# A change to a kernel

A Trainium2 kernel in Tile. Each change is traced through the code before it is run; then its result is given, and at the end why.

## The inputs

From the reference program:

~~~python
kernel_name = 'mk_adj_seq_d2_adj_256_3fcf72'
def setup_inputs(seed: int = 0):
    np.random.seed(seed)
    _w = jnp.asarray
    def _rec_inputs():
        import jax
        import jax.numpy as jnp
        _gk = jax.random.key(seed)
        x = -0.0002928 + 1 * jax.random.normal(jax.random.fold_in(_gk, 1), (16, 1024, 256), jnp.float32)
        _w = (1.0 + jnp.arange(1024, dtype=jnp.float32)) ** -0.5
        _w = _w / _w.mean()
        _pij = jnp.clip(0.0078125 * _w[:, None] * _w[None, :], 0.0, 1.0)
        _a = jax.random.uniform(jax.random.fold_in(_gk, 2), (1024, 1024)) < _pij
        _a = jnp.logical_or(_a, jnp.swapaxes(_a, -1, -2))
        _a = jnp.logical_or(_a, jnp.eye(1024, dtype=bool))
        _af = _a.astype(jnp.float32)
        _af = _af * jax.random.uniform(jax.random.fold_in(_gk, 3), (1024, 1024), jnp.float32, 0.05, 5.41998)
        adj = _af
        return x, adj
    x, adj = _rec_inputs()
    def _L0_gnn_setup():
        import jax, jax.numpy as jnp
        import numpy as np
        B, N, D_IN, D_OUT = (4, 4096, 256, 256)
        key = jax.random.key(seed)
        k1, k2, k3, k4, k5 = jax.random.split(key, 5)
        return {'data': jax.random.normal(k1, (B, N, D_IN), dtype=jnp.float32), 'bias1': jax.random.normal(k2, (N, N), dtype=jnp.float32), 'W1': jax.random.normal(k3, (D_OUT, D_IN), dtype=jnp.float32) * (1.0 / np.sqrt(D_IN)), 'W2': jax.random.normal(k4, (D_OUT,), dtype=jnp.float32) * (1.0 / np.sqrt(D_OUT)), 'b2': jax.random.normal(k5, (1,), dtype=jnp.float32) * 0.01, 'bias2': jnp.zeros((D_OUT,), dtype=jnp.float32)}
    _L0_gnn_all = _L0_gnn_setup()
    _L0_gnn_in = {k: v for k, v in _L0_gnn_all.items() if k in ('W1', 'W2', 'b2', 'bias2', )}
    del _L0_gnn_all
    def _L1_gnn_setup():
        import jax, jax.numpy as jnp
        import numpy as np
        B, C, D = (16, 128, 256)
        key = jax.random.key(seed)
        ks = jax.random.split(key, 12)
        s = 0.05
        return {'h_t': jax.random.normal(ks[0], (B, C, D), jnp.float32), 'A_a': jax.random.normal(ks[1], (C, C), jnp.float32) * s, 'A_m': jax.random.normal(ks[2], (C, C), jnp.float32) * s, 'W1': jax.random.normal(ks[3], (2 * D, D), jnp.float32) * s, 'b1': jax.random.normal(ks[4], (D,), jnp.float32) * s, 'W2': jax.random.normal(ks[5], (D, 1), jnp.float32) * s, 'b2': jax.random.normal(ks[6], (1,), jnp.float32) * s, 'Wa': jax.random.normal(ks[7], (D, D), jnp.float32) * s, 'ba': jax.random.normal(ks[8], (D,), jnp.float32) * s, 'Wm': jax.random.normal(ks[9], (D, D), jnp.float32) * s, 'bm': jax.random.normal(ks[10], (D,), jnp.float32) * s, 'beta1': jnp.float32(1.0), 'beta2': jnp.float32(1.0), 'beta3': jnp.float32(1.0)}
    _L1_gnn_all = _L1_gnn_setup()
    _L1_gnn_in = {k: v for k, v in _L1_gnn_all.items() if k in ('W1', 'b1', 'W2', 'b2', 'Wa', 'ba', 'Wm', 'bm', 'beta1', 'beta2', 'beta3', )}
    del _L1_gnn_all
    return {
        "x": x,
        "adj": adj,
        "L0_gnn_W1": _L0_gnn_in["W1"],
        "L0_gnn_W2": _L0_gnn_in["W2"],
        "L0_gnn_b2": _L0_gnn_in["b2"],
        "L0_gnn_bias2": _L0_gnn_in["bias2"],
        "L1_gnn_W1": _L1_gnn_in["W1"],
        "L1_gnn_b1": _L1_gnn_in["b1"],
        "L1_gnn_W2": _L1_gnn_in["W2"],
        "L1_gnn_b2": _L1_gnn_in["b2"],
        "L1_gnn_Wa": _L1_gnn_in["Wa"],
        "L1_gnn_ba": _L1_gnn_in["ba"],
        "L1_gnn_Wm": _L1_gnn_in["Wm"],
        "L1_gnn_bm": _L1_gnn_in["bm"],
        "L1_gnn_beta1": _L1_gnn_in["beta1"],
        "L1_gnn_beta2": _L1_gnn_in["beta2"],
        "L1_gnn_beta3": _L1_gnn_in["beta3"],
    }
~~~

## The kernel

This version passes the check below. Parts that the changes do not touch are left out, as marked.

~~~python
from contextlib import ExitStack
import concourse.bass as bass
import concourse.tile as tile
from concourse import mybir
from concourse.masks import make_identity
from concourse._compat import with_exitstack
F32 = mybir.dt.float32
AF = mybir.ActivationFunctionType
ALU = mybir.AluOpType
AX = mybir.AxisListType
PSUM = bass.MemoryType.PSUM
P = 128
BANK = 512
GRP = 32
# ... lines 15 to 21 stand in the diff
WIDTHS = (8,) * 13 + (7, 6, 5, 4, 3, 3, 2, 1)
TILES = len(WIDTHS)
SLOTS = [(t, s) for t, width in enumerate(WIDTHS) for s in range(width)]
# ... lines 25 to 31 stand in the diff
def dense_layers(
    ctx: ExitStack,
    tc: tile.TileContext,
# ... lines 35 to 38 left out
    g0_b2: bass.AP,
    g0_bias2: bass.AP,
# ... lines 41 to 52 left out
):
    nc = tc.nc
    B, N, D = x.shape
    C = N // P
    H = D // P
    V = N // BANK
    const = ctx.enter_context(tc.tile_pool(name="const", bufs=1))
    xpool = ctx.enter_context(tc.tile_pool(name="xpool", bufs=1))
    ppool = ctx.enter_context(tc.tile_pool(name="ppool", bufs=4, space=PSUM))
    ident = const.tile([P, P], F32, name="ident")
# ... lines 63 to 71 left out
    def rows(src, name):
        t = const.tile([P, src.shape[0]], F32, name=name)
        nc.gpsimd.dma_start(out=t, in_=src.partition_broadcast(P))
        return t
    w2_bc = rows(g0_W2, "w2_bc")
    b2_0 = rows(g0_b2, "b2_0")
    bias2_bc = rows(g0_bias2, "bias2_bc")
# ... lines 79 to 82 left out
    wuv = const.tile([P, 2 * H, D], F32, name="wuv")
    nc.sync.dma_start(out=wuv, in_=g1_W1.rearrange("(h p) k -> p h k", p=P))
    wa = const.tile([P, H, D], F32, name="wa")
    nc.sync.dma_start(out=wa, in_=g1_Wa.rearrange("(h p) e -> p h e", p=P))
    wm = const.tile([P, H, D], F32, name="wm")
# ... lines 88 to 95 left out
    b2_1 = rows(g1_b2, "b2_1")
    be1 = rows(beta1, "be1")
    be2 = rows(beta2, "be2")
    be3 = rows(beta3, "be3")
    bz = rows(g1_ba, "ba_bc")
    bm_bc = rows(g1_bm, "bm_bc")
# ... lines 102 to 105 left out
    w1T = const.tile([P, H, D], F32, name="w1T")
    for i in range(H):
        pt = ppool.tile([P, BANK], F32, tag="ps", name="pt")
# ... lines 109 to 111 left out
    work = ctx.enter_context(tc.tile_pool(name="work", bufs=1))
# ... lines 113 to 120 left out
    def transposed(src, name, tag):
        t = work.tile([P, H, N], F32, name=name, tag=tag)
        per = BANK // P
        for h in range(H):
            for g in range(C // per):
                pt = ppool.tile([P, BANK], F32, tag="ps", name="pt")
# ... lines 127 to 134 left out
    def batch(b, following):
        xT = transposed(x_sb, "xT", "t0")
# ... lines 137 to 141 left out
        feats = work.tile([P, C, D], F32, name="feats", tag="t2")
        f1 = work.tile([P, C], F32, name="f1")
        for c in range(C):
            pf = ppool.tile([P, BANK], F32, tag="ps", name="pf")
# ... lines 146 to 159 left out
        frow = work.tile([P, N], F32, name="frow")
        per = BANK // P
        for g in range(V):
            pr = ppool.tile([P, BANK], F32, tag="ps", name="pr")
# ... lines 164 to 171 left out
        for c in range(C):
# ... lines 173 to 183 left out
            for g in range(V):
                pt = ppool.tile([P, BANK], F32, tag="ps", name="pt")
# ... lines 186 to 199 left out
        hT = transposed(hn, "hT", "t0")
        pu = work.tile([P, H, N], F32, name="pu")
        pw = work.tile([P, H, N], F32, name="pw")
# ... lines 203 to 219 left out
        mT = work.tile([P, H, N], F32, name="mT")
# ... lines 221 to 300 left out
        self.now = 0.0
    def at(self, time, emit):
        self.entries.append((time, len(self.entries), emit))
    def matmuls(self, columns, emit):
        self.at(self.now, emit)
        self.now += columns * 4 / 2400
        return self.now
# ... lines 308 to 333 left out
):
    nc = tc.nc
    B, N, D = x.shape
    C = N // P
    H = D // P
    NG = B // G
    I32 = mybir.dt.int32
    const = ctx.enter_context(tc.tile_pool(name="const", bufs=1))
    dram = ctx.enter_context(tc.tile_pool(name="dram", bufs=1, space=bass.MemoryType.DRAM))
    p1 = ctx.enter_context(tc.tile_pool(name="p1", bufs=4, space=PSUM))
    p2 = ctx.enter_context(tc.tile_pool(name="p2", bufs=2, space=PSUM))
    ctx.enter_context(tc.manual_schedule())
    ident = const.tile([P, P], F32, name="ident")
    make_identity(nc, ident)
    adj_sb = const.tile([P, C, N], F32, name="adj_sb")
    adj_view = adj.rearrange("(c p) n -> p c n", p=P)
# ... lines 350 to 356 stand in the diff
    keep = list_stack.enter_context(tc.tile_pool(name="lists", bufs=1, side="right"))
# ... lines 358 to 364 stand in the diff
    def rows(src, name, pool=const):
# ... lines 366 to 377 stand in the diff
    nc.scalar.dma_start(out=b1_k, in_=g1_b1.rearrange("(h p) -> p h", p=P))
    uv_in = keep.tile([P, 2, H, D], F32, name="uv_in")
    for i in range(2):
        nc.scalar.dma_start(
            out=uv_in[:, i],
# ... lines 383 to 412 stand in the diff
            nc.tensor.transpose(pt[:, o * P : (o + 1) * P], w1_in[:, o, i * P : (i + 1) * P], ident)
        nc.vector.tensor_copy(w1T[:, i, :D], pt[:, :D])
# ... lines 415 to 428 stand in the diff
        out=upper,
        in_=upper,
# ... lines 431 to 436 left out
    ones = const.tile([P, P], F32, name="ones")
    nc.gpsimd.memset(ones, 1.0)
# ... lines 439 to 460 stand in the diff
        nc.vector.tensor_tensor(total, signs[:, H : H + 1], signs[:, H + 1 : H + 2], ALU.add)
        nc.vector.tensor_scalar(many[:, 0:1], total, float(HALF - 1), None, ALU.is_gt)
        nc.vector.tensor_scalar(many[:, 1:2], total, float(D - HALF), None, ALU.is_lt)
        below = keep.tile([P, H], F32, name="below")
        nc.vector.tensor_tensor(below, number, rank, ALU.subtract)
        nc.vector.tensor_scalar(below, below, float(HALF), None, ALU.add)
        place = keep.tile([P, H], F32, name="place")
# ... lines 468 to 475 stand in the diff
                across,
                place[:, h : h + 1],
                w2_k[:, h : h + 1],
                ALU.is_equal,
                ALU.mult,
            )
            nc.vector.tensor_scalar(
                to_place[:, 1, h, :], to_place[:, 0, h, :], -1.0, None, ALU.mult
# ... lines 484 to 511 stand in the diff
                pw[:, :R],
                lhsT=b1_rep[:, k, :],
                rhs=to_place[:, 0, k, :],
# ... lines 515 to 517 left out
        nc.vector.tensor_copy(bu, pw[:, :R])
        nc.vector.memset(bu[:, HALF - 1 : HALF], -BIG)
    table_d = dram.tile([TILES * P, W + 1], F32, name="table_d")
    sa_d = [dram.tile([N * N, G], F32, name=f"sa_d{i}") for i in range(NG)]
# ... lines 522 to 525 left out
    hT_d = {b: dram.tile([P, H * N], F32, name=f"hT_d{b}") for b in LATER}
# ... lines 527 to 537 left out
    def edges():
# ... lines 539 to 550 left out
        at = keep.tile([P, lists, most], I32, name="at")
        recs = [keep.tile([P, r, W + 1], F32, name=f"rec{n}") for n, r in enumerate(ROUNDS)]
        def prepare():
# ... lines 554 to 556 left out
            for q in range(SEGS):
                part = slice(q * HUB, (q + 1) * HUB)
                nc.gpsimd.iota(
                    rev_h[part],
                    [[-P, C], [-1, HUB]],
                    base=N - HUB * q,
# ... lines 563 to 569 stand in the diff
            for to, pattern, first in (
                (rev, [[-1, N]], N),
# ... lines 572 to 574 left out
            ):
                nc.gpsimd.iota(
                    to,
                    pattern,
                    base=first,
# ... lines 580 to 596 left out
        def counted(n):
            seen = keys.tile([P, N], F32, name="key", tag="key")
            src = hub if n == 0 else adj_sb[:, n - 1, :]
# ... lines 600 to 610 left out
        def placed():
            small = [P, lists, most]
            wide = [P, W - 1, lists]
# ... lines 614 to 619 left out
            nc.vector.tensor_reduce(full, reach, AX.X, ALU.add)
            rest = keep.tile([P, lists], F32, name="rest")
            nc.vector.scalar_tensor_tensor(rest, full, -float(W), count, ALU.mult, ALU.add)
            nc.vector.tensor_tensor(
                pieces[:, 1:, :],
                rest.unsqueeze(1).to_broadcast(wide),
                kinds.unsqueeze(2).to_broadcast(wide),
                ALU.is_equal,
# ... lines 628 to 636 stand in the diff
            while s < K:
                wider = keep.tile([P, K], F32, name=f"total{s}")
                nc.vector.tensor_copy(wider[:, :s], total[:, :s])
                nc.vector.tensor_tensor(
                    wider[:, s:], total[:, s:], total[:, : K - s], ALU.add
                )
                total, s = wider, 2 * s
            begin = keep.tile([P, W, lists], F32, name="begin")
            start = begin.rearrange("p k l -> p (k l)")
# ... lines 646 to 649 left out
            end = keep.tile([P, lists], F32, name="end")
# ... lines 651 to 662 left out
            nc.vector.tensor_tensor(where, where, whole, ALU.add)
            nc.vector.tensor_scalar(at, where, skip, None, ALU.add)
            over = keep.tile([P, lists], F32, name="over")
            nc.vector.tensor_tensor(over, count, listable, ALU.is_gt)
            more = keep.tile([P, W], F32, name="more")
            nc.vector.tensor_tensor(
                more, total.rearrange("p (k l) -> p k l", l=lists)[:, :, lists - 1], room, ALU.is_gt
            )
            worst = keep.tile([P, 3], F32, name="worst")
            nc.vector.tensor_reduce(worst[:, 0:1], over, AX.X, ALU.max)
# ... lines 673 to 681 stand in the diff
            if n == 0:
                key = key[:, : N // SEGS]
                nc.vector.scalar_tensor_tensor(key, hub, 0.0, rev_h, ALU.not_equal, ALU.mult)
            else:
                nc.vector.scalar_tensor_tensor(
                    key, adj_sb[:, n - 1, :], 0.0, rev, ALU.not_equal, ALU.mult
# ... lines 688 to 709 left out
        def decode():
# ... lines 711 to 718 left out
            nc.vector.scalar_tensor_tensor(
                flat,
                tab[:, :, W].unsqueeze(2).to_broadcast([P, TILES, W]),
                float(N),
                v,
                ALU.mult,
                ALU.add,
            )
            none = keep.tile([P, TILES, W], F32, name="none")
            nc.vector.tensor_scalar(none, key, 0.0, float(2 * N * N), ALU.is_equal, ALU.mult)
# ... lines 729 to 738 stand in the diff
            for r in range(ROUNDS[n]):
                time += 4.4
# ... lines 741 to 747 stand in the diff
        for q in range(C):
            nc.tensor.transpose(
                pt[:, q * P : (q + 1) * P], held[b][:, q, h * P : (h + 1) * P], ident
            )
    def keep_turned(b, h):
        if h == 0:
            st["xT"] = work.tile([P, H, N], F32, name="xT")
            nc.scalar.copy(st["xT"][:, h, :], st.pop(("turn", b, h)))
        else:
            nc.vector.tensor_copy(st["xT"][:, h, :], st.pop(("turn", b, h)))
    def add_bias(b):
        nc.vector.tensor_tensor(
            held[b], held[b], bias2_bc.unsqueeze(1).to_broadcast([P, C, D]), ALU.add
# ... lines 761 to 781 stand in the diff
            c = 2 * c2 + i
            for h in range(H):
                nc.tensor.matmul(
                    pf[:, i, : D + 1],
                    lhsT=st["xT"][:, h, c * P : (c + 1) * P],
                    rhs=w1T[:, h, :],
                    start=(h == 0),
                    stop=(h == H - 1),
                )
# ... lines 791 to 803 stand in the diff
            nc.scalar.activation(
                feats[:, c, :D], pf[:, i, :D], AF.Copy, scale=feats[:, c, D : D + 1]
            )
        if c2 == C // 2 - 1:
            nc.vector.tensor_tensor(f_most, f_most, f99, ALU.max)
            nc.vector.tensor_tensor(f_least, f_least, f99, ALU.min)
# ... lines 810 to 816 stand in the diff
        top = st["top", b, c] = two.tile([P, 1], F32, name="top")
        nc.vector.tensor_tensor_reduce(
            e, e, adj_sb[:, c, :], -1.0, BIG, ALU.add, ALU.min, accum_out=top
        )
    def exponentials(b, c):
        e = st["e", b, c]
        nc.scalar.activation(e, e, AF.Exp, bias=st.pop(("top", b, c)), scale=-1.0)
    def turn_e(b, c):
        e = st.pop(("e", b, c))
        pt = st["pt", b, c] = p2.tile([P, 2 * BANK], F32, tag="p2", name="pt2")
# ... lines 827 to 842 left out
    def keep_h(b, c):
# ... lines 844 to 847 left out
        nc.vector.scalar_tensor_tensor(hn, pv[:, :D], inv, hn, ALU.mult, ALU.add)
    def turn_h(b, i):
        ph = st["ph"] = p1.tile([P, H, 2 * P], F32, tag="p1", name="ph")
        for h in range(H):
            for k in range(2):
                nc.tensor.transpose(
                    ph[:, h, k * P : (k + 1) * P],
                    held[b][:, 2 * i + k, h * P : (h + 1) * P],
                    ident,
                )
# ... lines 858 to 864 stand in the diff
        pp = st["pp", side, k] = p1.tile([P, BANK], F32, tag="p1", name=f"pp{side}")
        for h in range(H):
            nc.tensor.matmul(
                pp[:, :R],
                lhsT=st["hTi", b, i][:, h, k * P : (k + 1) * P],
                rhs=wuv[:, side, h, :],
                start=(h == 0),
                stop=(h == H - 1),
            )
    def keep_end(b, i, side, k):
        if k == 0:
            st["end", side] = two.tile([P, 2, R], F32, name=f"end{side}")
        e, pp = st["end", side], st.pop(("pp", side, k))
        if side == 0:
            nc.vector.tensor_tensor(e[:, k, :], pp[:, :R], bu, ALU.add)
        else:
            nc.scalar.copy(e[:, k, :], pp[:, :R])
        if k == 1:
            g, j = divmod(b, G)
            rows = slice(2 * i * P, (2 * i + 2) * P)
            nc.sync.dma_start(
                out=(pu_d, pw_d)[side][g][rows, j * R : (j + 1) * R].rearrange(
                    "(c p) k -> p c k", p=P
                ),
                in_=e,
            )
# ... lines 891 to 911 left out
    def put_off(b):
        nc.sync.dma_start(out=h_d[b], in_=held[b].rearrange("p c d -> p (c d)"))
        for half in range(2):
            nc.sync.dma_start(
                out=hT_d[b].rearrange("p (h n) -> p h n", h=H)[
                    :, :, half * BANK : (half + 1) * BANK
                ],
# ... lines 919 to 936 stand in the diff
        for c in range(C):
            nc.tensor.matmul(
                pm,
                lhsT=held[b][:, c, h * P : (h + 1) * P],
                rhs=adj_sb[:, c, span],
                start=(c == 0),
                stop=(c == C - 1),
# ... lines 944 to 950 stand in the diff
    def product(b, i):
        pz = st["pz", i] = p1.tile([P, 2, D], F32, tag="p1", name="pz")
        for k in range(2):
            at = (2 * i + k) * P % BANK
            for h in range(H):
                nc.tensor.matmul(
                    pz[:, k, :],
                    lhsT=st["mT"][:, h, at : at + P],
                    rhs=wm[:, h, :],
                    start=(h == 0),
                    stop=(h == H - 1),
# ... lines 962 to 968 stand in the diff
        nc.sync.dma_start(
            out=zb_d[g][2 * i * P : (2 * i + 2) * P, j * D : (j + 1) * D].rearrange(
                "(c p) k -> p c k", p=P
            ),
            in_=zb,
# ... lines 974 to 980 stand in the diff
        if s == 0:
            gu = st["gu", t] = pools["gath"].tile([P, G * R], F32, name="gu", bufs=4)
# ... lines 983 to 988 left out
        gv = st["gv", k] = pools["gath"].tile([P, G * R], F32, name="gv", bufs=GV)
# ... lines 990 to 1034 left out
    def scores(g, start, pace, on_vector):
        for k in range(len(SLOTS)):
            time = start + k * pace
            def first(k=k):
# ... lines 1039 to 1112 left out
    def add_bz(g, vc):
        zg = st["zg", g, vc]
        nc.vector.tensor_tensor(zg, zg, bz.unsqueeze(1).to_broadcast([P, G, D]), ALU.add)
    def store_z(g, vc):
        zg = st.pop(("zg", g, vc))
        nc.vector.tensor_tensor(zg, zg, st["pzg", g, vc], ALU.add)
        nc.sync.dma_start(
            out=out[g * G : (g + 1) * G, vc * P : (vc + 1) * P, :].rearrange("b p k -> p b k"),
            in_=zg,
        )
    def clear(g, k):
# ... lines 1124 to 1137 stand in the diff
    def before(b, c, time):
        times.at(time, lambda: logits(b, c))
        times.at(time + 1.4, lambda: add_adj(b, c))
        times.at(time + 4.5, lambda: exponentials(b, c))
    def transposes(b, c):
        end = times.matmuls(C * P, lambda: turn_e(b, c))
        times.at(end + 0.3, lambda: keep_eT(b, c))
    def attention(b, c):
        end = times.matmuls(C * (D + 1), lambda: attend(b, c))
        times.at(end + 0.6, lambda: keep_h(b, c))
# ... lines 1148 to 1160 stand in the diff
    def products(b, *ids):
        for i in ids:
            time = times.matmuls(4 * D, lambda i=i: product(b, i))
            times.at(time + 0.3, lambda i=i: keep_product(b, i))
# ... lines 1165 to 1254 stand in the diff
            times.at(45.0 + 310.0 * n / (NG * pieces), lambda g=g, k=k: clear(g, k))
    times.at(max(made, started[0] - 30.0), list_stack.close)
    times.at(
        max(made, started[0] - 29.0),
        lambda: pools.update(gath=ctx.enter_context(tc.tile_pool(name="gath", bufs=1))),
# ... lines 1260 to 1262 left out
    def check():
# ... lines 1264 to 1266 left out
        pe = p1.tile([P, BANK], F32, tag="p1", name="pe")
        for i in range(2):
            nc.tensor.matmul(
                pe[0:1, i * P : (i + 1) * P],
                lhsT=ends_f[:, i : i + 1],
                rhs=ident,
                start=True,
                stop=True,
            )
# ... lines 1276 to 1307 stand in the diff
        end_of = times.matmuls(2 * C * D, lambda p=(g, vc, half): gather(*p))
        if half == 0:
            times.at(when[i] + 0.05, lambda g=g, vc=vc: st.update({("pzg", g, vc): st["pzg"]}))
# ... lines 1311 to 1334 stand in the diff
def tile_graph_layers(ctx: ExitStack, tc: tile.TileContext, *args):
    nc = tc.nc
    I32 = mybir.dt.int32
    hold = ctx.enter_context(tc.tile_pool(name="hold", bufs=1))
# ... lines 1339 to 1385 left out
~~~

## The check

Each version is built for the chip and then run in the instruction-level simulator with its race detector on. The run must end, and the outputs must be finite and agree with the reference within bounds. A version can fail by a data race, a semaphore race, a deadlock, NaN or inf, wrong values, a read of memory that it has not written, or a refusal by the build. The simulator fills memory that was never written with NaN and refuses most reads of bytes that still belong to an earlier tile. Tile gives a tile its slot at its first write; tiles of one tag take their slots in the order in which the code first writes them, while other ready work may be reordered; a deadlock over slots is found when the kernel is built.

## Change 1, to the kernel above

~~~diff
--- before.py
+++ after.py
@@ -15,7 +15,7 @@
 SLOPE = 0.01
 NEG = -1.0
 BIG = 3.0e38
-SPAN = 5000.0
+SPAN = 2500.0
 GV = 8
 G = 4
 W = 8
@@ -25,7 +25,7 @@
 HUB = 32
 SEGS = P // HUB
 ROUNDS = (11, 10, 6, 5, 4, 4, 4, 4, 4)
-LATER = (0, 1, 2, 3)
+LATER = (0, 1, 2, 3, 14)
 HALF = 136
 R = 2 * HALF
 @with_exitstack
@@ -350,7 +350,7 @@
     x_view = x.rearrange("b (c p) d -> b p c d", p=P)
     first_stack = ExitStack()
     first = first_stack.enter_context(tc.tile_pool(name="first", bufs=1, side="right"))
-    xs = first_stack.enter_context(tc.tile_pool(name="xs", bufs=2, side="right"))
+    dense = ctx.enter_context(tc.tile_pool(name="dense", bufs=1))
     work = first_stack.enter_context(tc.tile_pool(name="work", bufs=1, side="right"))
     two = first_stack.enter_context(tc.tile_pool(name="two", bufs=2, side="right"))
     list_stack = ExitStack()
@@ -358,7 +358,7 @@
     keys = list_stack.enter_context(tc.tile_pool(name="keys", bufs=2, side="right"))
     held = {}
     def load_x(b):
-        held[b] = xs.tile([P, C, D], F32, name="xh")
+        held[b] = dense.tile([P, C, D], F32, name="xh", bufs=2)
         nc.sync.dma_start(out=held[b], in_=x_view[b])
     w1_in = keep.tile([P, H, D], F32, name="w1_in")
     nc.sync.dma_start(out=w1_in, in_=g0_W1.rearrange("(h p) i -> p h i", p=P))
@@ -366,12 +366,13 @@
         t = pool.tile([P, src.shape[0]], F32, name=name)
         nc.scalar.dma_start(out=t, in_=src.partition_broadcast(P))
         return t
-    b2_0 = rows(g0_b2, "b2_0")
     load_x(0)
     for c in range(C):
         nc.sync.dma_start(out=adj_sb[:, c, :], in_=adj_view[:, c, :])
     w2_col0 = const.tile([P, H, 1], F32, name="w2_col0")
     nc.scalar.dma_start(out=w2_col0, in_=g0_W2.rearrange("(h p o) -> p h o", p=P, o=1))
+    b2_0 = rows(g0_b2, "b2_0")
+    bias2_bc = rows(g0_bias2, "bias2_bc", first)
     w2_k = keep.tile([P, H], F32, name="w2_k")
     nc.scalar.dma_start(out=w2_k, in_=g1_W2.rearrange("(h p) o -> p (h o)", p=P))
     b1_k = keep.tile([P, H], F32, name="b1_k")
@@ -383,30 +384,34 @@
             in_=g1_W1[i * D : (i + 1) * D].rearrange("(h p) k -> p h k", p=P),
         )
     wa = first.tile([P, H, D], F32, name="wa")
-    nc.scalar.dma_start(out=wa, in_=g1_Wa.rearrange("(h p) e -> p h e", p=P))
     wm = const.tile([P, H, D], F32, name="wm")
-    nc.scalar.dma_start(out=wm, in_=g1_Wm.rearrange("(h p) e -> p h e", p=P))
-    bias2_bc = rows(g0_bias2, "bias2_bc", first)
-    b2_1 = rows(g1_b2, "b2_1")
-    be1 = rows(beta1, "be1")
-    be2 = rows(beta2, "be2")
-    be3 = rows(beta3, "be3")
-    bz = rows(g1_ba, "ba_bc")
-    bm_bc = rows(g1_bm, "bm_bc", keep)
-    nc.vector.tensor_scalar(bm_bc, bm_bc, be3, None, ALU.mult)
-    nc.vector.scalar_tensor_tensor(bz, bz, be2, bm_bc, ALU.mult, ALU.add)
-    nc.vector.tensor_scalar(wa, wa, be2, 0.5, ALU.mult, ALU.mult)
-    nc.vector.tensor_scalar(wm, wm, be3, None, ALU.mult)
     b2_h = const.tile([P, 1], F32, name="b2_h")
-    nc.vector.tensor_scalar(b2_h, b2_1, 0.5, None, ALU.mult)
-    b2_s = const.tile([P, 1], F32, name="b2_s")
-    nc.vector.tensor_scalar(b2_s, b2_0, SLOPE, None, ALU.mult)
-    w2_rep = keep.tile([P, H, P], F32, name="w2_rep")
-    nc.vector.memset(w2_rep, 1.0)
-    for o in range(H):
-        nc.vector.tensor_scalar(w2_rep[:, o, :], w2_rep[:, o, :], w2_col0[:, o, :], None, ALU.mult)
+    be1 = const.tile([P, 1], F32, name="be1")
+    bz = const.tile([P, D], F32, name="ba_bc")
+    bm_bc = keep.tile([P, D], F32, name="bm_bc")
+    be2 = keep.tile([P, 1], F32, name="be2")
+    be3 = keep.tile([P, 1], F32, name="be3")
+    def load_second():
+        nc.gpsimd.dma_start(out=wa, in_=g1_Wa.rearrange("(h p) e -> p h e", p=P))
+        nc.gpsimd.dma_start(out=wm, in_=g1_Wm.rearrange("(h p) e -> p h e", p=P))
+        for to, src in (
+            (b2_h, g1_b2),
+            (be1, beta1),
+            (be2, beta2),
+            (be3, beta3),
+            (bz, g1_ba),
+            (bm_bc, g1_bm),
+        ):
+            nc.gpsimd.dma_start(out=to, in_=src.partition_broadcast(P))
+    def scale_second():
+        nc.vector.tensor_scalar(bm_bc, bm_bc, be3, None, ALU.mult)
+        nc.vector.scalar_tensor_tensor(bz, bz, be2, bm_bc, ALU.mult, ALU.add)
+        nc.vector.tensor_scalar(wa, wa, be2, 0.5, ALU.mult, ALU.mult)
+        nc.vector.tensor_scalar(wm, wm, be3, None, ALU.mult)
+        nc.vector.tensor_scalar(b2_h, b2_h, 0.5, None, ALU.mult)
+    warm = const.tile([P, 1], F32, name="warm")
+    nc.scalar.copy(warm, ident[:, 0:1])
     w1T = first.tile([P, H, D + 1], F32, name="w1T")
-    wrow = first.tile([P, H, P], F32, name="wrow")
     for i in range(H):
         pt = p1.tile([P, BANK], F32, tag="p1", name="pt")
         for o in range(H):
@@ -415,14 +420,15 @@
         pw = p1.tile([P, BANK], F32, tag="p1", name="pw")
         for o in range(H):
             nc.tensor.matmul(
-                pw[:, :P],
+                pw[:, :1],
                 lhsT=w1_in[:, o, i * P : (i + 1) * P],
-                rhs=w2_rep[:, o, :],
+                rhs=w2_col0[:, o, :],
                 start=(o == 0),
                 stop=(o == H - 1),
             )
-        nc.vector.tensor_copy(wrow[:, i, :], pw[:, :P])
-        nc.vector.tensor_copy(w1T[:, i, D : D + 1], pw[:, :1])
+        nc.vector.tensor_scalar(w1T[:, i, D : D + 1], pw[:, :1], 1.0 - SLOPE, None, ALU.mult)
+    b2_s = const.tile([P, 1], F32, name="b2_s")
+    nc.vector.tensor_scalar(b2_s, b2_0, 2.0 - 2.0 * SLOPE, None, ALU.mult)
     upper = const.tile([P, P], F32, name="upper")
     nc.gpsimd.memset(upper, 1.0)
     nc.gpsimd.affine_select(
@@ -439,22 +445,26 @@
     many = const.tile([P, 2], F32, name="many")
     wuv = first.tile([P, 2, H, R], F32, name="wuv")
     bu = first.tile([P, R], F32, name="bu")
-    def sorted_columns():
-        number = keep.tile([P, H], F32, name="number")
+    number = keep.tile([P, H], F32, name="number")
+    across = keep.tile([P, R], F32, name="across")
+    up = keep.tile([P, H], F32, name="up")
+    signs = keep.tile([P, 2 * H], F32, name="signs")
+    to_place = keep.tile([P, 2, H, R], F32, name="to_place")
+    b1_rep = keep.tile([P, H, P], F32, name="b1_rep")
+    def number_columns():
         nc.gpsimd.iota(
             number, [[P, H]], base=0, channel_multiplier=1, allow_small_or_imprecise_dtypes=True
         )
-        across = keep.tile([P, R], F32, name="across")
         nc.gpsimd.iota(
             across, [[1, R]], base=0, channel_multiplier=0, allow_small_or_imprecise_dtypes=True
         )
-        up = keep.tile([P, H], F32, name="up")
+    def rank_columns():
         nc.vector.tensor_scalar(up, w2_k, 0.0, None, ALU.is_ge)
         ps = p1.tile([P, BANK], F32, tag="p1", name="ps")
         nc.tensor.matmul(ps[:, 0:H], lhsT=upper, rhs=up, start=True, stop=True)
         nc.tensor.matmul(ps[:, H : 2 * H], lhsT=ones, rhs=up, start=True, stop=True)
-        signs = keep.tile([P, 2 * H], F32, name="signs")
         nc.vector.tensor_copy(signs, ps[:, : 2 * H])
+    def place_columns():
         rank = signs[:, 0:H]
         nc.vector.tensor_tensor(rank[:, 1:2], rank[:, 1:2], signs[:, H : H + 1], ALU.add)
         total = keep.tile([P, 1], F32, name="total")
@@ -468,8 +478,6 @@
         nc.vector.tensor_tensor(place, rank, below, ALU.subtract)
         nc.vector.tensor_tensor(place, place, up, ALU.mult)
         nc.vector.tensor_tensor(place, place, below, ALU.add)
-        to_place = keep.tile([P, 2, H, R], F32, name="to_place")
-        b1_rep = keep.tile([P, H, P], F32, name="b1_rep")
         for h in range(H):
             nc.vector.tensor_scalar(
                 to_place[:, 0, h, :],
@@ -484,28 +492,33 @@
             )
             nc.vector.tensor_copy(to_place[:, 1, h, HALF - 1 : HALF], w2_k[:, h : h + 1])
             nc.vector.tensor_scalar(b1_rep[:, h, :], ones, b1_k[:, h : h + 1], None, ALU.mult)
-        for i in range(2):
-            turned_w = keep.tile([P, H, D], F32, name=f"turned{i}")
-            pt = p2.tile([P, 2 * BANK], F32, tag="p2", name="pt2")
-            for k in range(H):
-                for h in range(H):
-                    nc.tensor.transpose(
-                        pt[:, (k * H + h) * P : (k * H + h + 1) * P],
-                        uv_in[:, i, h, k * P : (k + 1) * P],
-                        ident,
-                    )
-            nc.scalar.copy(turned_w.rearrange("p h d -> p (h d)"), pt[:, : H * D])
+    turned_w = {}
+    def turn_columns(i):
+        pt = turned_w["pt", i] = p2.tile([P, 2 * BANK], F32, tag="p2", name="pt2")
+        for k in range(H):
             for h in range(H):
-                pw = p1.tile([P, BANK], F32, tag="p1", name="pw")
-                for k in range(H):
-                    nc.tensor.matmul(
-                        pw[:, :R],
-                        lhsT=turned_w[:, k, h * P : (h + 1) * P],
-                        rhs=to_place[:, i, k, :],
-                        start=(k == 0),
-                        stop=(k == H - 1),
-                    )
-                nc.scalar.copy(wuv[:, i, h, :], pw[:, :R])
+                nc.tensor.transpose(
+                    pt[:, (k * H + h) * P : (k * H + h + 1) * P],
+                    uv_in[:, i, h, k * P : (k + 1) * P],
+                    ident,
+                )
+    def keep_columns(i):
+        turned_w[i] = keep.tile([P, H, D], F32, name=f"turned{i}")
+        nc.scalar.copy(
+            turned_w[i].rearrange("p h d -> p (h d)"), turned_w["pt", i][:, : H * D]
+        )
+    def sort_columns(i, h):
+        pw = p1.tile([P, BANK], F32, tag="p1", name="pw")
+        for k in range(H):
+            nc.tensor.matmul(
+                pw[:, :R],
+                lhsT=turned_w[i][:, k, h * P : (h + 1) * P],
+                rhs=to_place[:, i, k, :],
+                start=(k == 0),
+                stop=(k == H - 1),
+            )
+        nc.scalar.copy(wuv[:, i, h, :], pw[:, :R])
+    def sort_bias():
         pw = p1.tile([P, BANK], F32, tag="p1", name="pw")
         for k in range(H):
             nc.tensor.matmul(
@@ -563,7 +576,7 @@
                     channel_multiplier=0,
                     allow_small_or_imprecise_dtypes=True,
                 )
-                nc.scalar.dma_start(
+                nc.gpsimd.dma_start(
                     out=hub[part].rearrange("p (j i) -> p j i", i=HUB),
                     in_=adj[:HUB].rearrange("u (j q i) -> u q j i", q=SEGS, i=HUB)[:, q],
                 )
@@ -628,9 +641,11 @@
             )
             K = W * lists
             flat = pieces.rearrange("p k l -> p (k l)")
+            yield
             pc = p1.tile([P, BANK], F32, tag="p1", name="pc")
             nc.tensor.matmul(pc[:, 0:K], lhsT=upper, rhs=flat, start=True, stop=True)
             nc.tensor.matmul(pc[:, K : 2 * K], lhsT=ones, rhs=flat, start=True, stop=True)
+            yield
             total = keep.tile([P, K], F32, name="total0")
             nc.vector.tensor_copy(total, pc[:, K : 2 * K])
             s = 1
@@ -673,9 +688,11 @@
             nc.vector.tensor_reduce(worst[:, 1:2], more, AX.X, ALU.max)
             nc.vector.tensor_reduce(worst[:, 2:3], many, AX.X, ALU.max)
             nc.vector.tensor_reduce(over[:, 0:1], worst, AX.X, ALU.max)
+            yield
             pl = p1.tile([P, BANK], F32, tag="p1", name="pl")
             nc.tensor.matmul(pl[:, :1], lhsT=ones, rhs=over[:, 0:1], start=True, stop=True)
             nc.vector.tensor_scalar(bad, pl[:, :1], 0.0, None, ALU.is_gt)
+            yield
         key_of = {}
         def keyed(n):
             key = keys.tile([P, N], F32, name="key", tag="key")
@@ -729,10 +746,14 @@
             nc.vector.tensor_tensor(flat, flat, none, ALU.add)
             nc.vector.tensor_copy(idx_s, flat)
         prepare()
-        sorted_columns()
+        number_columns()
+        load_second()
+        times.at(48.0, scale_second)
         for n in range(lists):
             times.at(36.0 + 1.2 * n, lambda n=n: counted(n))
-        times.at(50.0, placed)
+        steps = placed()
+        for time in (50.0, 52.5, 53.0, 72.0):
+            times.at(time, lambda: next(steps))
         time = 66.0
         for n in range(lists):
             times.at(time, lambda n=n: keyed(n))
@@ -741,7 +762,7 @@
                 times.at(time, lambda n=n, r=r: listed(n, r))
         times.at(time + 5.0, decode)
         return time + 6.0
-    pools = {"dense": work}
+    pools = {}
     st = {}
     def turn(b, h):
         pt = st["turn", b, h] = p2.tile([P, 2 * BANK], F32, tag="p2", name="pt2")
@@ -761,21 +782,15 @@
         )
     def rows_of_f(b):
         pr = st["pr"] = p2.tile([P, 2 * BANK], F32, tag="p2", name="pr")
-        for k in range(2):
-            for h in range(H):
-                nc.tensor.matmul(
-                    pr[:, k * BANK : (k + 1) * BANK],
-                    lhsT=wrow[:, h, :],
-                    rhs=st["xT"][:, h, k * BANK : (k + 1) * BANK],
-                    start=(h == 0),
-                    stop=(h == H - 1),
-                )
+        for c in range(C):
+            nc.tensor.transpose(
+                pr[:, c * P : (c + 1) * P],
+                st["f99"][:, c : c + 1].to_broadcast([P, P]),
+                ident,
+            )
     def keep_f(b):
-        frow = st["frow"] = work.tile([P, N], F32, name="frow")
-        nc.scalar.activation(frow, st.pop("pr"), AF.Identity, bias=b2_0)
-        gb = st["gb"] = work.tile([P, 1], F32, name="gb")
-        nc.vector.tensor_reduce(gb, frow, AX.X, ALU.max)
-        nc.vector.tensor_scalar(gb, gb, -SLOPE, b2_s, ALU.mult, ALU.add)
+        st["frow"] = work.tile([P, N], F32, name="frow")
+        nc.scalar.activation(st["frow"], st.pop("pr"), AF.Identity, bias=b2_s)
     def features(b, c2):
         pf = st["pf", c2] = p2.tile([P, 2, BANK], F32, tag="p2", name="pf")
         for i in range(2):
@@ -791,13 +806,16 @@
     def keep_features(b, c2):
         if c2 == 0:
             st["feats", b] = two.tile([P, C, D + 1], F32, name="feats")
-            st["f99"] = work.tile([P, C], F32, name="f99")
+            st["f99"] = two.tile([P, C], F32, name="f99")
         feats, f99, pf = st["feats", b], st["f99"], st.pop(("pf", c2))
         nc.vector.tensor_scalar(
-            f99[:, 2 * c2 : 2 * c2 + 2], pf[:, :, D], b2_0, 1.0 - SLOPE, ALU.add, ALU.mult
+            f99[:, 2 * c2 : 2 * c2 + 2], pf[:, :, D], -2.0 * SPAN, 2.0 * SPAN, ALU.max, ALU.min
         )
         nc.scalar.activation(
-            feats[:, 2 * c2 : 2 * c2 + 2, D], pf[:, :, D], AF.Exp, bias=st["gb"], scale=SLOPE
+            feats[:, 2 * c2 : 2 * c2 + 2, D],
+            f99[:, 2 * c2 : 2 * c2 + 2],
+            AF.Exp,
+            scale=SLOPE / (1.0 - SLOPE),
         )
         for i in range(2):
             c = 2 * c2 + i
@@ -810,7 +828,7 @@
     def logits(b, c):
         e = st["e", b, c] = two.tile([P, N], F32, name="e", bufs=3)
         nc.scalar.activation(
-            e, st["frow"], AF.Relu, bias=st["f99"][:, c : c + 1], scale=1.0 - SLOPE
+            e, st["frow"], AF.Relu, bias=st["f99"][:, c : c + 1], scale=1.0
         )
     def add_adj(b, c):
         e = st["e", b, c]
@@ -858,7 +876,7 @@
     def keep_hT(b, i):
         half, at = divmod(2 * i * P, BANK)
         if at == 0:
-            st["hT", b, half] = work.tile([P, H, BANK], F32, name=f"hT{half}")
+            st["hT", b, half] = dense.tile([P, H, BANK], F32, name=f"hT{half}")
         st["hTi", b, i] = st["hT", b, half][:, :, at : at + 2 * P]
         nc.scalar.copy(st["hTi", b, i], st.pop("ph"))
     def end(b, i, side, k):
@@ -919,18 +937,14 @@
                 in_=st["hT", b, half],
             )
     def take_up(b):
-        held[b] = pools["late"].tile([P, C, D], F32, name="h_again", bufs=1)
+        held[b] = dense.tile([P, C, D], F32, name="xh", bufs=2)
         nc.sync.dma_start(out=held[b].rearrange("p c d -> p (c d)"), in_=h_d[b])
-        for half in range(2):
-            st["hT", b, half] = pools["late"].tile(
-                [P, H, BANK], F32, name=f"hT_again{half}", bufs=1
-            )
-            nc.sync.dma_start(
-                out=st["hT", b, half],
-                in_=hT_d[b].rearrange("p (h n) -> p h n", h=H)[
-                    :, :, half * BANK : (half + 1) * BANK
-                ],
-            )
+    def take_up_hT(b, half):
+        st["hT", b, half] = dense.tile([P, H, BANK], F32, name=f"hT{half}")
+        nc.sync.dma_start(
+            out=st["hT", b, half],
+            in_=hT_d[b].rearrange("p (h n) -> p h n", h=H)[:, :, half * BANK : (half + 1) * BANK],
+        )
     def message(b, half, h):
         span = slice(half * BANK, (half + 1) * BANK)
         pm = st["pm", h] = p1.tile([P, BANK], F32, tag="p1", name="pm")
@@ -944,7 +958,7 @@
             )
     def keep_message(b, half, h):
         if h == 0:
-            st["mT"] = pools["dense"].tile([P, H, BANK], F32, name="mT", bufs=1)
+            st["mT"] = dense.tile([P, H, BANK], F32, name="mT")
         nc.vector.tensor_tensor(
             st["mT"][:, h, :], st.pop(("pm", h)), st["hT", b, half][:, h, :], ALU.mult
         )
@@ -962,7 +976,7 @@
                 )
     def keep_product(b, i):
         g, j = divmod(b, G)
-        zb = pools["dense"].tile([P, 2, D], F32, name="zb", bufs=2)
+        zb = dense.tile([P, 2, D], F32, name="zb", bufs=2)
         nc.vector.scalar_tensor_tensor(
             zb, held[b][:, 2 * i : 2 * i + 2, :], be1, st.pop(("pz", i)), ALU.mult, ALU.add
         )
@@ -974,7 +988,7 @@
         )
     PARTS = [16, 32, 48, 64, 80, 96, 112, 124, 131, len(SLOTS)]
     AHEAD = 6
-    SA = 4
+    SA = 3
     late = []
     def fetch(g, k):
         t, s = SLOTS[k]
@@ -1124,14 +1138,16 @@
         flat = sa_d[g].rearrange("n g -> (n g)").rearrange("(k p z) -> k p z", p=P, z=1024)
         nc.sync.dma_start(out=flat[k], in_=zero)
     pieces = N * N * G // (P * 1024)
-    def begin(b):
-        end = times.matmuls(1024, lambda: turn(b, 0))
-        times.at(end + 0.3, lambda: keep_turned(b, 0))
-        end = times.matmuls(1024, lambda: turn(b, 1))
-        times.at(end + 0.3, lambda: keep_turned(b, 1))
+    def begin(b, h):
+        end = times.matmuls(1024, lambda: turn(b, h))
+        times.at(end + 0.3, lambda: keep_turned(b, h))
+        if h:
+            times.at(end + 1.5, lambda: add_bias(b))
     def begin_f(b):
-        end = times.matmuls(4 * BANK, lambda: rows_of_f(b))
-        times.at(end + 0.3, lambda: keep_f(b))
+        end = times.matmuls(1024, lambda: rows_of_f(b))
+        times.at(end + 0.1, lambda: keep_f(b))
+        for c in range(3):
+            before(b, c, end + 1.5 + 2.5 * c)
     def begin_features(b, c2):
         end = times.matmuls(4 * (D + 1), lambda: features(b, c2))
         times.at(end + 0.3, lambda: keep_features(b, c2))
@@ -1148,13 +1164,19 @@
     def turned_ends(b, i):
         end = times.matmuls(4 * P, lambda: turn_h(b, i))
         times.at(end + 0.3, lambda: keep_hT(b, i))
-    def both_ends(b, i):
-        for side in range(2):
-            for k in range(2):
-                time = times.matmuls(2 * R, lambda side=side, k=k: end(b, i, side, k))
-                times.at(time + 0.3, lambda side=side, k=k: keep_end(b, i, side, k))
+    def half_end(b, i, side, k):
+        time = times.matmuls(2 * R, lambda: end(b, i, side, k))
+        times.at(time + 0.3, lambda: keep_end(b, i, side, k))
+    def one_end(b, i, side):
+        for k in range(2):
+            half_end(b, i, side, k)
+    def weigh_ends(b, i):
         time = times.matmuls(4 * D, lambda: weighed(b, i))
         times.at(time + 0.3, lambda: keep_weighed(b, i))
+    def both_ends(b, i):
+        one_end(b, i, 0)
+        one_end(b, i, 1)
+        weigh_ends(b, i)
     def messages(b, half, h):
         time = times.matmuls(C * BANK, lambda: message(b, half, h))
         times.at(time + 0.3, lambda: keep_message(b, half, h))
@@ -1165,90 +1187,109 @@
         return time + 1.0
     times = Timetable()
     made = edges()
-    times.now = 14.0
-    begin(0)
-    times.at(times.now + 3.0, lambda: add_bias(0))
-    times.now += 2.0
-    begin_f(0)
+    times.at(9.0, rank_columns)
+    times.now = 11.0
+    begin(0, 0)
+    begin(0, 1)
+    times.now += 1.5
     for c2 in range(C // 2):
         begin_features(0, c2)
-    for c in range(3):
-        before(0, c, times.now + 3.0 * c)
-    times.now += 8.0
+    times.now += 1.0
+    begin_f(0)
+    times.at(times.now + 9.0, place_columns)
+    for i in range(2):
+        end_of = times.matmuls(512, lambda i=i: turn_columns(i))
+        times.at(end_of + 0.3, lambda i=i: keep_columns(i))
+    times.now += 6.0
     started = []
     for b in range(B):
-        dense = b > 0 and b - 1 not in LATER
+        at_once = b > 0 and b - 1 not in LATER
+        more = b + 1 < B
         if b:
+            weigh_ends(b - 1, 2)
             turned_ends(b - 1, 3)
-        transposes(b, 0)
+            half_end(b - 1, 2, 1, 1)
+        if at_once:
+            messages(b - 1, 0, 0)
+            transposes(b, 0)
+            before(b, 3, times.now)
         if b:
-            both_ends(b - 1, 3)
+            one_end(b - 1, 3, 0)
+            one_end(b - 1, 3, 1)
+        if not at_once:
+            transposes(b, 0)
+            before(b, 3, times.now)
+        if b:
+            weigh_ends(b - 1, 3)
             if b - 1 in LATER:
                 times.at(times.now, lambda b=b: put_off(b - 1))
             if b % G == 0:
                 started.append(times.now + 16.0)
-        before(b, 3, times.now)
         transposes(b, 1)
-        if dense:
-            messages(b - 1, 0, 0)
+        before(b, 4, times.now)
+        if at_once:
+            messages(b - 1, 0, 1)
         attention(b, 0)
-        before(b, 4, times.now)
+        if at_once:
+            products(b - 1, 0, 1)
         transposes(b, 2)
-        if dense:
-            messages(b - 1, 0, 1)
+        before(b, 5, times.now)
         attention(b, 1)
-        before(b, 5, times.now)
+        if b == 0:
+            for i in range(2):
+                for h in range(H):
+                    times.matmuls(2 * R, lambda i=i, h=h: sort_columns(i, h))
+            times.matmuls(2 * R, sort_bias)
+        if at_once:
+            messages(b - 1, 1, 0)
+        if at_once:
+            messages(b - 1, 1, 1)
         transposes(b, 3)
-        if dense:
-            products(b - 1, 0, 1)
+        before(b, 6, times.now)
+        time = products(b - 1, 2, 3) if at_once else times.now
+        if more:
+            times.at(time, lambda b=b: load_x(b + 1))
+        else:
+            times.at(time, lambda: take_up(LATER[0]))
         attention(b, 2)
-        if dense:
-            messages(b - 1, 1, 0)
-        before(b, 6, times.now)
         transposes(b, 4)
-        if dense:
-            messages(b - 1, 1, 1)
+        before(b, 7, times.now)
+        turned_ends(b, 0)
         attention(b, 3)
-        before(b, 7, times.now)
+        both_ends(b, 0)
         transposes(b, 5)
-        time = products(b - 1, 2, 3) if dense else times.now
-        if b + 1 < B:
-            times.at(time, lambda b=b: load_x(b + 1))
-        turned_ends(b, 0)
+        turned_ends(b, 1)
         attention(b, 4)
-        both_ends(b, 0)
+        if more:
+            begin(b + 1, 0)
+        both_ends(b, 1)
+        if more:
+            begin(b + 1, 1)
         transposes(b, 6)
-        turned_ends(b, 1)
         attention(b, 5)
-        both_ends(b, 1)
+        if more:
+            begin_features(b + 1, 0)
         transposes(b, 7)
-        if b + 1 < B:
-            begin(b + 1)
-            times.at(times.now + 3.0, lambda b=b: add_bias(b + 1))
+        attention(b, 6)
         turned_ends(b, 2)
-        attention(b, 6)
-        both_ends(b, 2)
-        if b + 1 < B:
+        if more:
+            begin_features(b + 1, 1)
+            begin_features(b + 1, 2)
+        else:
+            times.now += 1.0
+        one_end(b, 2, 0)
+        if more:
+            begin_features(b + 1, 3)
+        half_end(b, 2, 1, 0)
+        attention(b, 7)
+        if more:
             begin_f(b + 1)
-            begin_features(b + 1, 0)
-            before(b + 1, 0, times.now + 1.5)
-            begin_features(b + 1, 1)
-        attention(b, 7)
-        if b + 1 < B:
-            before(b + 1, 1, times.now + 0.5)
-            begin_features(b + 1, 2)
-            before(b + 1, 2, times.now + 2.5)
-            begin_features(b + 1, 3)
-    times.now += 1.0
+    weigh_ends(B - 1, 2)
     turned_ends(B - 1, 3)
-    times.now += 1.0
+    half_end(B - 1, 2, 1, 1)
+    messages(B - 1, 0, 0)
     both_ends(B - 1, 3)
     started.append(times.now + 16.0)
-    for half in range(2):
-        for h in range(H):
-            messages(B - 1, half, h)
-        times.now += 1.0
-        time = products(B - 1, 2 * half, 2 * half + 1)
     for g in range(NG):
         for k in range(pieces):
             n = g * pieces + k
@@ -1276,32 +1317,37 @@
         wide = work.tile([1, 3], F32, name="wide")
         nc.vector.tensor_reduce(wide[:, 0:1], pe[0:1, :P], AX.X, ALU.max)
         nc.vector.tensor_reduce(wide[:, 1:2], pe[0:1, P : 2 * P], AX.X, ALU.min)
-        nc.vector.tensor_tensor(wide[:, 2:3], wide[:, 0:1], wide[:, 1:2], ALU.subtract)
+        nc.vector.tensor_scalar(wide[:, 1:2], wide[:, 1:2], -1.0, None, ALU.mult)
+        nc.vector.tensor_tensor(wide[:, 2:3], wide[:, 0:1], wide[:, 1:2], ALU.max)
         nc.vector.tensor_scalar(wide[:, 2:3], wide[:, 2:3], SPAN, None, ALU.is_gt)
         far = work.tile([1, 1], I32, name="far")
         nc.vector.tensor_tensor(far, wide[:, 2:3], bad[0:1, :], ALU.max)
         nc.sync.dma_start(out=flag, in_=far)
     def turn_over():
         first_stack.close()
-        pools["late"] = pools["dense"] = ctx.enter_context(
-            tc.tile_pool(name="late", bufs=2, side="right")
-        )
-    times.at(time + 0.5, check)
-    times.at(time + 1.0, turn_over)
+        pools["late"] = ctx.enter_context(tc.tile_pool(name="late", bufs=2, side="right"))
+    lead = times.now + 1.0
+    times.at(lead - 0.5, check)
+    times.at(lead - 0.4, turn_over)
+    messages(B - 1, 0, 1)
+    times.at(times.now + 1.0, lambda: take_up_hT(LATER[0], 0))
+    messages(B - 1, 1, 0)
+    products(B - 1, 0, 1)
+    messages(B - 1, 1, 1)
+    times.at(times.now + 1.0, lambda: take_up_hT(LATER[0], 1))
     order = [*range(1, NG - 1), 0, NG - 1]
     halves = [(g, vc, half) for g in order for vc in range(C) for half in range(2)]
     last = halves.index((NG - 1, 0, 0))
-    dense = {}
-    for i, b in enumerate(LATER):
-        at = 8 * i
-        dense[at] = lambda b=b: messages(b, 0, 0)
-        dense[at + 1] = lambda b=b: messages(b, 0, 1)
-        dense[at + 2] = lambda b=b: products(b, 0, 1)
-        dense[at + 3] = lambda b=b: messages(b, 1, 0)
-        dense[at + 4] = lambda b=b: messages(b, 1, 1)
-        dense[at + 5] = lambda b=b: products(b, 2, 3)
-    lead = time + 2.0
-    times.now = lead + 14.0
+    follows = {}
+    starts = (1, 9, 17, 24, 38)
+    for at, b in zip(starts, LATER):
+        follows[at] = lambda b=b: messages(b, 0, 0)
+        follows[at + 1] = lambda b=b: messages(b, 0, 1)
+        follows[at + 2] = lambda b=b: products(b, 0, 1)
+        follows[at + 3] = lambda b=b: messages(b, 1, 0)
+        follows[at + 4] = lambda b=b: messages(b, 1, 1)
+        follows[at + 5] = lambda b=b: products(b, 2, 3)
+    follows[0] = lambda: products(B - 1, 2, 3)
     when = []
     for i, (g, vc, half) in enumerate(halves):
         when.append(times.now)
@@ -1311,24 +1357,31 @@
         else:
             times.at(end_of - 3.0, lambda g=g, vc=vc: add_bz(g, vc))
             times.at(end_of + 0.5, lambda g=g, vc=vc: store_z(g, vc))
-        if i in dense:
-            dense[i]()
+        if i in follows:
+            follows[i]()
     ended = scores(
         NG - 1, started[-1], (when[last] - 30.0 - started[-1]) / len(SLOTS), lambda k: k % 8 == 7
     )
-    for i, b in enumerate(LATER):
-        times.at(lead + 1.0 if i == 0 else when[8 * i - 2] + 2.0, lambda b=b: take_up(b))
+    times.at(when[1] + 1.0, lambda: take_up(LATER[1]))
+    for i, at in enumerate(starts):
+        if i + 2 < len(LATER):
+            times.at(when[at + 6] + 2.0, lambda b=LATER[i + 2]: take_up(b))
+        if i + 1 < len(LATER):
+            for half, k in ((0, 2), (1, 5)):
+                times.at(
+                    when[at + k] + 1.0, lambda b=LATER[i + 1], half=half: take_up_hT(b, half)
+                )
     for n, (g, half) in enumerate((g, half) for g in order for half in range(2)):
-        due = lead + 0.1 * n if n < 3 else when[(n - 3) // 2 * 16 + 14 + (n - 3) % 2] + 0.1
+        due = lead + (0.2, 8.0, 24.0)[n] if n < 3 else when[(n - 3) // 2 * 16 + 14 + (n - 3) % 2] + 0.1
         times.at(due, lambda g=g, half=half: load_ha(g, half))
     for i, (g, vc, half) in enumerate(halves):
-        due = lead + 0.15 + 0.1 * i if i < SA else when[i - SA] + 0.1
+        due = lead + (0.1, 7.9, 16.0)[i] if i < SA else when[i - SA] + 0.1
         if g + 1 == NG:
             due = max(due, ended + 0.1 + 0.01 * i)
         times.at(due, lambda p=(g, vc, half): load_sa(*p))
         times.at(when[i] - 5.0, lambda p=(g, vc, half): weigh_sa(*p))
         if half == 0:
-            due = lead + 0.2 * i + 0.3 if i < 6 else when[i - 4] + 0.7
+            due = when[0] - 12.0 + 2.0 * i if i < 6 else when[i - 4] + 0.7
             times.at(due, lambda g=g, vc=vc: load_zb(g, vc))
     times.run()
 @with_exitstack
~~~

### Trace

1. Hunks in order.
 - `SPAN` 5000→2500; `LATER` gains 14.
 - Pool `xs` goes and pool `dense` (left side, bufs=1) appears; `xh` gets bufs=2 there.
 - Weight loads move: `load_second` puts `wa`, `wm`, `b2_h`, `be1..3`, `bz`, `bm_bc` on the gpsimd queue, and `scale_second` runs at 48.0.
 - `wrow` and `w2_rep` go; column D of `w1T` is scaled by 0.99; `b2_s` = 1.98·b2.
 - `sorted_columns` is split into `number_columns`, `rank_columns`, `place_columns`, `turn_columns`, `keep_columns`, `sort_columns`, `sort_bias`.
 - `placed` becomes a generator.
 - `rows_of_f` becomes eight transposes of a broadcast `f99` column; `keep_f`, `keep_features`, `logits` change; `f99` moves to `two`.
 - `hT{half}`, `mT`, `zb` move to `dense`; `take_up` is split, with `take_up_hT`.
 - `SA` 4→3.
 - The batch loop, the tail for batch B-1, `check`, `turn_over`, `follows` and the reload times are rewritten.

2. `placed`: are there as many `next` calls as yields? Yields stand after `flat`, after the two `pc` matmuls, after `worst`/`over`, and after `bad`: four. The calls are at 50, 52.5, 53 and 72: four, so no StopIteration. `at` is made in the third piece (53), ahead of `keyed`/`listed` from 66.

3. Columns. `Timetable.matmuls` emits at `self.now`, then adds columns·4/2400. From 11.0: two turns of 1.71 give 14.4, +1.5 = 15.9; four feature pairs of 1.71 give 22.8; +1.0; `rows_of_f` 1.71 gives 25.5. `place_columns` is at 34.5, after `rank_columns` at 9.0, so `signs` and `up` exist. `turn_columns` runs at 25.5 and 26.4 with copies 0.3 after each end. `sort_columns` follows `attention(0, 1)` at about 45.2, so `to_place`, `b1_rep` and `turned_w[i]` are all written. The first `both_ends(0, 0)` comes near 61, after `wuv`, `bu`, and the scaled `wa` (48.0).

4. Arithmetic. Before: relu(0.99(f_n+b2) + 0.99(f_c+b2)). After: relu(0.99f_n + 1.98·b2 + 0.99f_c), the same. The key factor exp(0.01/0.99·0.99f) = exp(0.01f) differs from the old one by a per-batch constant; the visible normaliser `inv` suggests it cancels, though the denominator lines are left out. The Exp input is clamped to ±5000, so its argument stays within ±50.5 and finite.

5. Is the new row source right? `transpose(pr[:, c*P:(c+1)*P], f99[:, c:c+1].to_broadcast([P,P]), ident)` gives out[i,j] = f99[j,c], fp32 in and out, 128 columns inside one bank of the two-bank `pr`. Nothing accumulates there. The Trainium skill (PSUM) has the first-matmul flag clear status bits only, leaving data, so neighbouring columns survive.

6. `e`, bufs=3, batch 0: logits at 27, 29.5, 32; exponentials at 31.5, 34, 36.5. `turn_e(0,0)` at 33.2, `turn_e(0,1)` at 34.9, `turn_e(0,2)` near 40. The fourth `e` is written from 34.9, after the first was read. Later batches, with s the end of `begin_f`: exponentials at s+6, 8.5, 11, and the first turn at s+7.1 or s+10.3. `st["f99"]` is replaced after `attention(b, 5)`; `logits(b, 7)` was emitted after `transposes(b, 4)`. Both hold.

7. `xh`, two slots. For b=1..14, does `load_x(b+1)` overwrite live `held[b-1]`? It waits for the time returned by `products(b - 1, 2, 3)` (last end+1.0, past `keep_product` at +0.3), or comes after `put_off(b-1)`. At b=15, `take_up(0)` takes the slot of 14, after `put_off(14)`.

8. `hT0`/`hT1`, one slot each. Middle trip: `messages(b-1,1,1)` precedes `turned_ends(b, 0)`. Tail: `take_up_hT(LATER[0], 0)` is at +1.0 after `messages(15,0,1)`, whose `keep_message` is at +0.3; half 1 likewise. Closed by those offsets.

9. `first_stack` closes at lead−0.4 = now+0.6; the last `keep_weighed` is at +0.3 and `check` at +0.5. `mT`, `zb`, `hT`, `xh` now live in `dense`, which stays open, so later messages are safe from the closing.

10. `mT`, one slot. `keep_message` has `if h == 0: st["mT"] = dense.tile(...)`, and `product` reads `st["mT"][:, h, at : at + P]` for h=0,1 when its lambda is emitted. In the loop: (0,0), (0,1), products 0,1, then (1,0), (1,1), products 2,3. In `follows`: at, at+1, at+2, then at+3, the same order.

11. The tail differs: `messages(B - 1, 0, 1)`, `messages(B - 1, 1, 0)`, `products(B - 1, 0, 1)`, `messages(B - 1, 1, 1)`. Do products 0 and 1 still see half 0? Let t be the end of `messages(15,0,1)`.
 - t+0.3: `keep_message(15,0,1)` completes the half-0 tile.
 - t: `message(15,1,0)` is emitted, ending at t + 4096·4/2400 = t+6.83.
 - t+6.83: `product(15,0)` is emitted and binds the half-0 `mT`, correctly.
 - t+7.13: `keep_message(15,1,0)` makes a new `mT` and writes only `[:, 0, :]`, with half 1.
 - t+6.83+1.71 = t+8.53: `product(15,1)` is emitted and looks up `st["mT"]`, now the new tile.
 - t+10.24: `message(15,1,1)` is emitted; `[:, 1, :]` is written near t+17.4.

12. So `product(15,1)` with h=1 reads `mT[:, 1, 256:384]` and then `mT[:, 1, 384:512]` of a tile whose second plane has no write yet. The slot is the sole `mT` slot in `dense`, and those bytes still hold the earlier tile's half-0 data. Its h=0 read takes half-1 columns, wrong as well. Could a dependency save it? The read names the new tile, and the h=1 write comes later in emission, so nothing makes the read wait for it. `Timetable.run` is left out; entries carry (time, index), and places such as `load_sa` before `gather` need time order.

13. Remaining: `products(15,2,3)` in `follows[0]` comes after both half-1 writes and before `messages(0,0,0)` at index 1. The starts 1, 9, 17, 24, 38 leave six indices each without overlap. `SA`=3 indexes a three-entry tuple. `dense` holds 16+8+4+4 = 32 KiB per partition; the full total cannot be formed from the printed lines.

14. Weighing: the loads, splits and slots examined hold, but the batch-15 `mT` replacement between `product(15,0)` and `product(15,1)` is fixed by the timetable numbers, so it is certain. Wrong values would follow, but the read of the unwritten plane is met first. Forecast: a read of unwritten or earlier-tile data.

Verdict before the run: it reads memory that it has not written, or goes out of bounds (chance of passing: 4 in 100).

### Result

The version read memory that it had not written, or went out of bounds.

~~~text
RuntimeError: Attempt to read data for sbuf tensor mT_13764 (id: 1504) accessed memory that's potentially conflicting with
  - mT_13582 (line 961, id: 1480)
~~~

## Trying a fix

Steps 11 and 12 found this: the message's mT_13764 (id 1504) is the tile being read, likely batch 15's half-1 tile, and mT_13582 (id 1480, line 961) the earlier owner. Both half-0 products must be emitted before half 1 replaces `st["mT"]`, yet after `keep_message(15,0,1)`, 0.3 later.

~~~diff
--- before.py
+++ after.py
@@ -1332,6 +1332,7 @@
     messages(B - 1, 0, 1)
     times.at(times.now + 1.0, lambda: take_up_hT(LATER[0], 0))
+    times.now += 1.0
+    products(B - 1, 0, 1)
     messages(B - 1, 1, 0)
-    products(B - 1, 0, 1)
     messages(B - 1, 1, 1)
     times.at(times.now + 1.0, lambda: take_up_hT(LATER[0], 1))
~~~

With t the end of `messages(15,0,1)`, its keep is at t+0.3, the products at t+1.0 and t+2.7, and the half-1 tile appears near t+11.5, so each product sees a complete half-0 tile. A bare swap would have read plane 1 too early. `times.now` moves only later entries by 1.0; `lead` is already fixed. The tile count is unchanged. A second fault among the many moved loads could have been hidden. Chance of passing: 80 in 100.

The patched version passed the check.

The run confirms that the refused read is gone; the patched version was not run on a chip. The patch touches only batch 15's tail, so the pass also settles the "likely" above: the refused read was there. The patch cures the fault by emission order. It gives up the half-1 message between half 0's keep and its products, leaving a gap of 1.0. "moves only later entries by 1.0" is false: `message(15,1,0)` moves 4.41 later, the half-0 products 5.83 earlier. A name per half with two `mT` slots would be another place, for 4 KiB more.

## Why change 1 failed

`product` looks up `st["mT"]` when it is emitted, and `keep_message` replaces that entry whenever `h == 0`. So every reader of one half must be emitted between that half's last keep and the next half's first. The rule comes from this code and from the stated check. Before the change the tail ran both messages of a half, added 1.0, then ran that half's products.

By the code, a chip would be harmed too (not run). Plane 1 would happen to hold the wanted half-0 bytes, but plane 0 holds half-1 messages, so batch 15's rows 256 to 511 would be wrong.

The trace in hindsight. The forecast was right. Step 11 decided it, by placing `keep_message(15,1,0)` between the two products; step 12 named the unwritten plane. Recounted: 6.83 per message, 1.71 per product, three `placed` pieces before `at` is used, 32 KiB in `dense`. Step 3 has one slip: the second `turn_columns` comes at 26.3, not 26.4, and nothing turns on it. The denominator in step 4 and `Timetable.run` in step 12 rested on left-out lines. The message bears out the emission order assumed in step 12. The patched version's pass settles, for the simulator, the doubts on `f99`, `e`, `xh`, `hT` and the closed stack. The second effect named in step 12, half-1 data read in plane 0, is gone from the patched version as well.

To carry over. When a timetable reorders work that shares a tile through a name looked up at emission, compute the emission time of every reader against the call that rebinds the name. Do this for a special tail as well as the steady loop, since here only the tail put `messages(B - 1, 1, 0)` ahead of the half-0 products.
